# A change to a kernel

A Trainium2 kernel in raw Bass. Each change is traced through the code before it is run; then its result is given, and at the end why.

## The inputs

From the reference program:

~~~python
kernel_name = 'mk_conv_attn_hybrid_d2_conv_nhwc256_r2_33e697'
~~~

The reference program's inputs, by name, type and shape:

~~~text
x: float32 [4, 32, 32, 128]
L0_conv_W_up: float32 [512, 128]
L0_conv_conv_w: float32 [256, 1, 4]
L0_conv_conv_b: float32 [256]
L0_conv_Wq: float32 [64, 4, 4]
L0_conv_Wk: float32 [64, 4, 4]
L0_conv_Wv: float32 [64, 4, 4]
L0_conv_W_i: float32 [8, 768]
L0_conv_b_i: float32 [8]
L0_conv_W_f: float32 [8, 768]
L0_conv_b_f: float32 [8]
L0_conv_norm_w: float32 [256]
L0_conv_skip: float32 [256]
L0_conv_W_down: float32 [128, 256]
L1_attn_fc_w: float32 [128, 128]
L1_attn_fc_b: float32 [128]
L1_attn_score_w: float32 [128]
L1_ffn_Wr: float32 [128, 8]
L1_ffn_br: float32 [8]
L1_ffn_ln_g: float32 [8, 128]
L1_ffn_ln_b: float32 [8, 128]
L1_ffn_W1: float32 [8, 128, 512]
L1_ffn_b1: float32 [8, 512]
L1_ffn_W2: float32 [8, 512, 128]
L1_ffn_b2: float32 [8, 128]
~~~

## The kernel

This version passes the check below. Parts that the changes do not touch are left out, as marked.

~~~python
from contextlib import ExitStack
import concourse.bass as bass
from concourse import mybir
ALU = mybir.AluOpType
ACT = mybir.ActivationFunctionType
AX = mybir.AxisListType
F32 = mybir.dt.float32
BF16 = mybir.dt.bfloat16
I32 = mybir.dt.int32
U32 = mybir.dt.uint32
P = 128
B = 4
C = 128
S = 1024
T = S // P
N = B * P
TOK = B * S
INNER = 256
HALVES = INNER // P
NH = 8
DH = INNER // NH
HPH = NH // HALVES
DE = DH + 1
BH = B * NH
# ... lines 25 to 43 left out
def bc(ap, axis, n):
    shape = list(ap.shape)
    shape.insert(axis, n)
    return ap.unsqueeze(axis).broadcast_to(shape)
class Ring:
# ... lines 49 to 51 left out
    ORDER = ([(n, "next") for n in NEXT_X]
             + [(n, "late") for n in ("y0", "y1", "down0", "down1", "hnT", "fc", "score")]
             + [("z0", "now"), ("z1", "now")] + [(n, "next") for n in NEXT_K]
             + [("tT", "late"), ("logit", "late")] + [(n, "next") for n in NEXT_U] + [("count", "late")])
# ... lines 56 to 61 stand in the diff
        self.base["end"] = self.base["last"] + len(self.names["last"])
        assert prologue % 2 == 0 and len(self.names["first"]) % 2 == 0 and self.per % 2 == 0
    def pick(self, *stages):
        return [n for n, stage in self.ORDER if stage in stages]
    def use(self, t, name):
        kind = {0: "first", T - 1: "last", T: "end"}.get(t, "middle") if isinstance(t, int) else "middle"
        n = self.base[kind] + self.names[kind].index(name)
        return n % 2, (n // 2 + (t - 1) * (self.per // 2) if kind == "middle" else n // 2)
def block_kernel(nc, a, out):
    ctx = ExitStack()
    with ctx:
# ... lines 73 to 77 left out
        def sem(name):
            if name not in sems:
                sems[name] = ctx.enter_context(nc.semaphore(name))
            return sems[name]
        xs = nc.dram_tensor("expert_rows", [E * REGION + ROWS, XW], F32).ap()
        y2 = nc.dram_tensor("expert_out", [2 * TOK, C], F32).ap()
# ... lines 84 to 90 left out
        before = sb("before", [P, P], BF16)
        ones_b = sb("ones_b", [P, P], BF16)
        headmask = sb("headmask", [P, HPH, DE])
        pick = sb("pick", [96, NH, B], BF16)
        neghead = sb("neghead", [96, NH], BF16)
# ... lines 96 to 103 left out
        hsum = sb("hsum", [96, NH], BF16)
# ... lines 105 to 111 left out
        wgT = sb("wgT", [P, 6, 2 * NH])
        kg = sb("kg", [P, HALVES, P + 2 * NH])
        mg = sb("mg", [P, HALVES, 2 * NH])
# ... lines 115 to 129 left out
        x_tok = sb("x_tok", [P, B, T, C])
        xT = sb("xT", [C, B, S])
# ... lines 132 to 142 left out
        qT = sb("qT", [P, HALVES, B, P])
        qpT = sb("qpT", [P, HALVES, B, P])
        kT = sb("kT", [P, HALVES, B, P])
        ktok = sb("ktok", [P, B, INNER])
        vext = sb("vext", [P, B, NH, DE])
        vs = sb("vs", [P, B, NH, DE])
        gates = sb("gates", [P, 2, B, NH])
# ... lines 150 to 163 left out
        gtok = sb("gtok", [P, 2, B, NH])
# ... lines 165 to 167 left out
        KV = sb("KV", [P, HALVES * B, HPH * DE])
        KVm = sb("KVm", [P, HALVES * B, HPH * DE])
# ... lines 170 to 176 left out
        hn = sb("hn", [P, B, NH, DH])
# ... lines 178 to 229 left out
        def over(buf, lo, *shape):
            flat = buf[:] if len(buf.shape) == 2 else buf[:].rearrange(
                {3: "p a b -> p (a b)", 4: "p a b c -> p (a b c)", 5: "p a b c d -> p (a b c d)"}[len(buf.shape)])
            n = 1
            for d in shape[1:]:
                n *= d
            v = flat[0:shape[0], lo:lo + n]
            if len(shape) == 3:
                return v.rearrange("p (a b) -> p a b", a=shape[1])
            if len(shape) == 4:
                return v.rearrange("p (a b c) -> p a b c", a=shape[1], b=shape[2])
            return v
        wup_n = over(hn, 0, P, 4, C)
        wdn_n = over(hn, 4 * C, C, INNER)
        fcw_n = over(hn, 4 * C + INNER, C, C)
        bdT = over(dd, 0, P, 3, HALVES, P)
        wg_n = over(dsq, 0, 2 * NH, 3 * INNER)
        lngb_n = over(dsq, 3 * INNER, 2 * E, C)
        b1n = over(xrow, 0, E, F)
        bparts = over(xrow.bitcast(BF16), 2 * F, E, 3, C)
        past = over(qT, 0, 1, MOE_TILES, E)
        ina = over(kT, 0, 1, MOE_TILES, E)
        rowt = over(cacc, 0, 1, MOE_TILES, E)
        xin = [over(vs, 0, P, 4, SUBS, XW), over(vext, 0, P, 4, SUBS, XW)]
        hidT = [over(sz, 0, P, FK, ROWS), over(sx, 0, P, FK, ROWS)]
        yout = over(yT, 0, P, OUTS, SUBS, C)
# ... lines 256 to 263 stand in the diff
        pO = [pb(f"pO{i}", [P, 512]) for i in range(2)]
        PRO = ([f"x{i}" for i in range(8)] + ["wup", "wdn", "fcw", "bd0", "bd1", "gate", "lnT"]
               + ["gmean", "gvar", "geffx", "geffm"] + ["b1"]
               + Ring.NEXT_X + Ring.NEXT_K + Ring.NEXT_U)
        ring = Ring(len(PRO))
        def use(t, name):
            if t is None:
                n = PRO.index(name)
                return n % 2, n // 2
            return ring.use(t, name)
        def claim(eng, t, name):
            bank, n = use(t, name)
            if not (isinstance(n, int) and n == 0):
                eng.wait_ge(sem(f"general{bank}_read"), n)
            return pG[bank], sem(f"general{bank}_written")
        def arrived(eng, t, name):
            bank, n = use(t, name)
            eng.wait_ge(sem(f"general{bank}_written"), n + 1)
            return pG[bank], sem(f"general{bank}_read")
# ... lines 283 to 285 left out
        def wait_apart(eng, semaphore, value):
            eng.wait_ge(semaphore, value)
            if not isinstance(value, int):
# ... lines 289 to 298 left out
        def _(sp):
            for b in range(B):
                for h in range(2):
                    sp.dma_start(x_tok[:, b, 4 * h:4 * h + 4, :],
                                 x_d[b, 512 * h:512 * h + 512, :].rearrange("(t p) c -> p t c", p=P)
                                 ).then_inc(sem(f"x_loaded{b}{h}"), 16)
            with nc.allow_non_contiguous_dma(reason="small weights, once"):
# ... lines 306 to 318 left out
                ] + [(bif[NH * b:NH * b + NH, k:k + 1], g(("L0_conv_b_i", "L0_conv_b_f")[k], "(h a) -> h a", a=1))
                     for b in range(B) for k in range(2)]:
                    sp.dma_start(dst, src).then_inc(sem("vectors_loaded"), 16)
            sp.dma_start(w1[:, :, :], a["L1_ffn_W1"].rearrange("e d f -> d e f")).then_inc(sem("w1_loaded"), 16)
            for e in range(E):
                sp.dma_start(w2[:, e, :, :], a["L1_ffn_W2"][e].rearrange("(k p) d -> p k d", p=P)
                             ).then_inc(sem("w2_loaded"), 16)
            sp.wait_ge(sem("bparts_made"), 1)
            for k in range(3):
                sp.dma_start(b2p[k:k + 1, :, :], bparts[:, k:k + 1, :]).then_inc(sem("b2p_made"), 16)
            sp.wait_ge(sem("tails_known"), 1)
            sp.wait_ge(sem("pool_tables_made"), 1)
            for e in range(E):
                row = sp.value_load(tailrow[0:1, e:e + 1], min_val=0, max_val=E * REGION - ROWS)
                sp.dma_start(xs[bass.ds(row, ROWS), :].rearrange("(j p) c -> p j c", p=P), bc(tail[:, :], 1, SUBS)
                             ).then_inc(sem("tails_written"), 16)
            sp.dma_start(xs[E * REGION:E * REGION + ROWS, :].rearrange("(j p) c -> p j c", p=P),
                         bc(tail[:, :], 1, SUBS)).then_inc(sem("tails_written"), 16)
            sp.wait_ge(sem("tails_written"), 16 * (E + 1))
            for k in range(2):
                for b in range(B):
                    sp.wait_ge(sem(f"scattered{k}{b}"), 16 * T)
            sp.wait_ge(sem("table_made"), 1)
            def load(i, u):
                row = sp.value_load(firstrow[0:1, bass.ds(i, 1)], min_val=0, max_val=E * REGION)
                sp.dma_start(xin[u // 4][:, u % 4], xs[bass.ds(row, ROWS), :].rearrange("(j p) c -> p j c", p=P)
# ... lines 345 to 347 left out
            with sp.Fori(1, ROUNDS) as r:
                for u in range(UNROLL):
                    sp.wait_ge(sem(f"y_sent{u}"), 16 * SUBS * r)
                    load(r * UNROLL + u, u)
# ... lines 352 to 361 stand in the diff
                for dst, src in [
                    (wup_n[:, :, :], g("L0_conv_W_up", "(o p) c -> p o c", p=P)),
                    (wdn_n[:, :], g("L0_conv_W_down")),
                    (fcw_n[:, :], g("L1_attn_fc_w")),
# ... lines 366 to 368 left out
                    (wg_n[0:NH, :], g("L0_conv_W_i")),
                    (wg_n[NH:2 * NH, :], g("L0_conv_W_f")),
                ]:
                    act.dma_start(dst, src).then_inc(sem("matrices_loaded"), 16)
            for i in range(8):
                bank, read = arrived(act, None, f"x{i}")
                nc.scalar.activation(xT[:, i // 2, 512 * (i % 2):512 * (i % 2) + 512], bank[:, :],
                                     ACT.Copy).then_inc(read, 1)
            bank, read = arrived(act, None, "wup")
            nc.scalar.activation(wupT[:, :, :].rearrange("p o c -> p (o c)"), bank[:, :], ACT.Copy).then_inc(read, 1)
            bank, read = arrived(act, None, "wdn")
            nc.scalar.activation(wdnT[:, :, :].rearrange("p o c -> p (o c)"), bank[:, 0:256],
                                 ACT.Copy).then_inc(read, 1)
            bank, read = arrived(act, None, "fcw")
# ... lines 383 to 392 left out
            def xm_copy(t, src):
                for f in range(HALVES):
                    bank, read = arrived(act, src, f"xm{f}")
# ... lines 396 to 398 left out
            def qkv(t, src):
                for b in range(B):
                    bank, read = arrived(act, src, f"k{b}")
                    if b == 0 and not (isinstance(t, int) and t == 0):
                        act.wait_ge(sem("state_summed"), t)
                    nc.scalar.activation(ktok[:, b, :].rearrange("p (f c) -> p f c", f=2),
# ... lines 405 to 409 left out
                    bank, read = arrived(act, src, f"v{b}")
                    nc.scalar.activation(vext[:, b, :, 0:DH], bank[:, 0:INNER].rearrange("p (h d) -> p h d", h=NH),
                                         ACT.Copy).then_inc(read, 1)
            def qkv2(t, src):
                bank, read = arrived(act, src, "gateT")
# ... lines 415 to 424 left out
                for n, (name, dst) in enumerate([("q0", qT[:, 0]), ("q1", qT[:, 1]), ("kT0", kT[:, 0]), ("kT1", kT[:, 1])]):
                    bank, read = arrived(act, src, name)
                    nc.scalar.activation(dst.rearrange("p b i -> p (b i)"), bank[:, :], ACT.Copy,
                                         scale=DH ** -0.5 if n < 2 else 1.0).then_inc(read, 1)
            def qkv3(t, src):
# ... lines 430 to 437 left out
                bank, read = arrived(act, src, "gtok")
                if not (isinstance(t, int) and t == 0):
                    act.wait_ge(sem("norm_taken"), 2 * t)
                nc.scalar.activation(gtok[:, 0].rearrange("p b h -> p (b h)"), bank[:, 0:BH],
                                     ACT.Copy).then_inc(sem("gscale_ready"), 1)
                nc.scalar.activation(gtok[:, 1].rearrange("p b h -> p (b h)"), bank[:, BH:2 * BH],
                                     ACT.Copy).then_inc(read, 1)
            def exps(t, h):
                act.wait_ge(sem("exponents_ready"), NH * t + h + 1)
                if not (isinstance(t, int) and t == 0 and h < 2):
                    act.wait_ge(sem("weighted"), NH * t + h - 1)
                nc.scalar.activation(D[:, h % 2].rearrange("p b i -> p (b i)"), pA[h % 2][:, :], ACT.Exp
                                     ).then_inc(sem("decay_ready"), 1)
            def out_copy(t, f):
                act.wait_ge(sem("half_ready"), 2 * t + f + 1)
                if not (isinstance(t, int) and t == 0):
# ... lines 454 to 457 left out
            def attn1(t, s):
                bank, read = arrived(act, t, "hnT")
                nc.scalar.activation(hnmT[:, :, :].rearrange("p b i -> p (b i)"), bank[:, :], ACT.Copy
                                     ).then_inc(read, 1)
            def attn1b(t, s):
                bank, read = arrived(act, t, "fc")
# ... lines 464 to 468 left out
            def attn3(t, s):
                bank, read = arrived(act, t, "tT")
                nc.scalar.activation(xtT[:, :, :].rearrange("p b i -> p (b i)"), bank[:, :], ACT.Copy
                                     ).then_inc(read, 1)
            def attn4(t, s):
                act.wait_ge(sem("pex_ready"), s + 1)
                nc.scalar.activation(pex[:, :, :], pex[:, :, :], ACT.Exp).then_inc(sem("pex_exp"), 1)
# ... lines 476 to 481 left out
            def silu_z(t):
                for f in range(HALVES):
                    bank, read = arrived(act, t, f"z{f}")
                    nc.scalar.activation(sz[:, f].rearrange("p b i -> p (b i)"), bank[:, :], ACT.Silu
                                         ).then_inc(read, 1)
            def step(t):
                first, last = (isinstance(t, int) and t == 0), (isinstance(t, int) and t == T - 1)
# ... lines 489 to 497 left out
                if not first:
                    attn1(t, t - 1)
                exps(t, 6)
                if not first:
# ... lines 502 to 507 left out
                if not first:
# ... lines 509 to 542 left out
            for t in range(T):
                act.wait_ge(sem("sum_done"), t + 1)
                act.dma_start(out_d[:, t * P:(t + 1) * P, :].rearrange("b p c -> p b c"),
                              x_tok[:, :, t, :]).then_inc(sem("stored"), 16)
            act.wait_ge(sem("stored"), 16 * T)
        @block.tensor
        def _(pe):
# ... lines 550 to 562 left out
            bank, written = claim(pe, None, "wdn")
# ... lines 564 to 566 left out
            bank, written = claim(pe, None, "fcw")
            tr(bank[:, 0:C], fcw_n[:, :], ident[:, :]).then_inc(written, 1)
            pe.wait_ge(sem("bdT_made"), 6)
            for f in range(HALVES):
                bank, written = claim(pe, None, f"bd{f}")
# ... lines 572 to 574 left out
            bank, written = claim(pe, None, "gate")
# ... lines 576 to 578 left out
            bank, written = claim(pe, None, "lnT")
            pe.wait_ge(sem("vectors_loaded"), 16 * 20)
            tr(bank[:, 0:2 * E], lngb_n[:, :], ident[0:16, 0:16]).then_inc(written, 1)
            bank, written = claim(pe, None, "gmean")
            pe.wait_ge(sem("gstats_done"), B)
            mm(bank[:, 0:B], avg4[:, :], gmv[:, :, 0], start=True, stop=True).then_inc(written, 1)
            bank, written = claim(pe, None, "gvar")
            pe.wait_ge(sem("gvar_in"), 1)
            mm(bank[:, 0:B], avg4[:, :], gv[:, :], start=True, stop=True).then_inc(written, 1)
            bank, written = claim(pe, None, "geffx")
            taken(pe, None, "gate")
# ... lines 590 to 593 left out
            bank, written = claim(pe, None, "geffm")
# ... lines 595 to 597 left out
            bank, written = claim(pe, None, "b1")
# ... lines 599 to 601 left out
            def up(t, src, lo, names):
                for f in range(HALVES):
                    bank, written = claim(pe, src, names[f])
                    if isinstance(t, int):
                        rhs = xT[:, :, P * t:P * t + P]
                    else:
                        rhs = xT[:, :, bass.ds(t * P, P)]
                    mm(bank[:, :], wupT[:, lo + f, :], rhs, start=True, stop=True).then_inc(written, 1)
            def qkv(t, src):
# ... lines 611 to 613 left out
                for b in range(B):
                    bank, written = claim(pe, src, f"k{b}")
# ... lines 616 to 622 left out
                    bank, written = claim(pe, src, f"v{b}")
# ... lines 624 to 626 left out
            def qkv2(t, src):
                bank, written = claim(pe, src, "gateT")
# ... lines 629 to 631 left out
                for w, names in ((0, ("q0", "q1")), (1, ("kT0", "kT1"))):
                    for f in range(HALVES):
                        bank, written = claim(pe, src, names[f])
                        mm(bank[:, :], bd[:, w, f, :], xact[:, f].rearrange("p b i -> p (b i)"),
                           start=True, stop=True).then_inc(written, 1)
            def qkv3(t, src):
                for f in range(HALVES):
                    bank, written = claim(pe, src, f"uq{f}")
# ... lines 640 to 643 left out
                bank, written = claim(pe, src, "gtok")
# ... lines 645 to 648 left out
            def head(t, h):
                f, q = h // HPH, DH * (h % HPH)
                if not (isinstance(t, int) and t == 0 and h < 2):
                    pe.wait_ge(sem("decay_ready"), NH * t + h - 1)
                A = pA[h % 2]
                mm(A[:, :], parts[:, 0, :], bc(pick[:, h, :], 2, P), start=True, stop=False)
# ... lines 655 to 657 left out
                if not (isinstance(t, int) and t == 0 and h < 2):
                    pe.wait_ge(sem("weighted"), NH * t + h - 1)
                for b in range(B):
                    last = mm(pS[h % 2][:, P * b:P * b + P], kT[q:q + DH, f, b, :], qT[q:q + DH, f, b, :],
                              start=True, stop=True)
                last.then_inc(sem("scores_ready"), 1)
            def from_state(t, f):
                if not (isinstance(t, int) and t == 0 and f == 0):
                    pe.wait_ge(sem("half_copied"), 4 * t + 2 * f)
                for b in range(B):
                    mm(pO[b // 2][:, (b % 2) * HPH * DE:(b % 2 + 1) * HPH * DE], qpT[:, f, b, :],
                       KVm[:, f * B + b, :], start=(b % 2 == 0), stop=False, skip_group_check=True)
            def values(t, h):
                pe.wait_ge(sem("weighted"), NH * t + h + 1)
# ... lines 672 to 677 left out
            def state(t):
                pe.wait_ge(sem("vs_ready"), t + 1)
                for b in range(B):
                    bank = (pA + pS)[b]
                    for f in range(HALVES):
                        last = mm(bank[:, f * HPH * DE:(f + 1) * HPH * DE], ktok[:, b, P * f:P * f + P],
                                  vs[:, b, HPH * f:HPH * f + HPH, :].rearrange("p h d -> p (h d)"),
                                  start=True, stop=True)
                last.then_inc(sem("state_summed"), 1)
            def attn1(t, s):
                bank, written = claim(pe, t, "hnT")
                pe.wait_ge(sem("h1_ready"), B * s + B)
                for b in range(B):
                    last = tr(bank[:, P * b:P * b + P], hnm[:, b, :], ident[:, :])
                last.then_inc(written, 1)
            def attn1b(t, s):
                bank, written = claim(pe, t, "fc")
# ... lines 695 to 697 left out
            def attn2(t, s):
                bank, written = claim(pe, t, "score")
                taken(pe, t, "fc")
# ... lines 701 to 703 left out
            def attn3(t, s):
                bank, written = claim(pe, t, "tT")
# ... lines 706 to 708 left out
                last.then_inc(written, 1)
            def attn3b(t, s):
                bank, written = claim(pe, t, "logit")
                taken(pe, t, "tT")
# ... lines 713 to 720 stand in the diff
                for b in range(B):
                    for b2 in range(b + 1, B):
                        mm(bank[:, E * b2:E * b2 + E], ones_b[:, :], selb[:, b, :], start=False, stop=False,
                           skip_group_check=True)
                    last = mm(bank[:, B * E:B * E + E], ones_b[:, :], selb[:, b, :], start=False, stop=(b == B - 1),
                              skip_group_check=True)
                last.then_inc(written, 1)
            def turn_heads(t, s):
                for f in range(HALVES):
                    bank, written = claim(pe, t, f"y{f}")
                    pe.wait_ge(sem("hn_ready"), 2 * s + f + 1)
                    for b in range(B):
                        last = tr(bank[:, P * b:P * b + P],
                                  hn[:, b, HPH * f:HPH * f + HPH, :].rearrange("p h d -> p (h d)"), ident[:, :])
                    last.then_inc(written, 1)
            def down(t, s):
                for k in range(2):
                    bank, written = claim(pe, t, f"down{k}")
# ... lines 739 to 751 left out
            def begin(t):
                pe.wait_ge(sem("parts_ready"), t + 1)
                if not (isinstance(t, int) and t == 0):
                    pe.wait_ge(sem("state_taken"), HALVES * B * t)
                head(t, 0)
            def step(t):
                first, last = (isinstance(t, int) and t == 0), (isinstance(t, int) and t == T - 1)
                if first:
# ... lines 760 to 764 left out
                pe.wait_ge(sem("state_ready"), t + 1)
# ... lines 766 to 769 left out
                if not first:
# ... lines 771 to 773 left out
                if not first:
# ... lines 775 to 780 left out
                if not first:
                    attn1(t, t - 1)
                head(t, 6)
                values(t, 5)
                if not first:
                    attn1b(t, t - 1)
                head(t, 7)
                values(t, 6)
                if not first:
# ... lines 790 to 798 stand in the diff
                    attn3(t, t - 1)
                    attn3b(t, t - 1)
                if not last:
# ... lines 802 to 814 stand in the diff
            attn4(T, T - 1)
            def turn_in(r, u):
                pe.wait_ge(sem(f"rows_loaded{u}"), 16 * (r + 1))
                if not (isinstance(r, int) and r == 0 and u < 2):
# ... lines 819 to 822 left out
            def hidden(r, u):
                i = UNROLL * r + u
                pe.wait_ge(sem("inputs_ready"), i + 1)
                if not (isinstance(r, int) and r == 0 and u < 2):
# ... lines 827 to 833 left out
            def result(r, u):
                i = UNROLL * r + u
                pe.wait_ge(sem("gelu_done"), i + 1)
                if not (isinstance(r, int) and r == 0 and u < 2):
# ... lines 838 to 845 left out
            def round_(r, more):
                for u in range(UNROLL):
# ... lines 848 to 854 left out
                    elif not (isinstance(r, int) and r == 0):
# ... lines 856 to 864 left out
        def _(dve):
# ... lines 866 to 874 left out
            chain(v.memset(KV[:, :, :], 0.0))
            chain(v.memset(mhalf[:, :], -0.5))
            chain(v.memset(eones[:, :], 1.0))
            v.memset(KVm[:, :, :], 0.0).then_inc(sem("state_ready"), 1)
            for i in range(8):
                bank, n = use(None, f"x{i}")
                dve.wait_ge(sem(f"general{bank}_read"), n + 1)
                v.bn_stats(gst[:, i // 2, i % 2, :], xT[:, i // 2, 512 * (i % 2):512 * (i % 2) + 512]
# ... lines 883 to 888 left out
            for w in range(3):
                for f in range(HALVES):
                    v.tensor_tensor(bdT[:, w, f, :].rearrange("p (n d) -> p n d", d=4),
                                    block4[:, :].rearrange("p (n d) -> p n d", d=4),
                                    bc(wqkv_n[:, w, f, :], 1, 32), ALU.mult).then_inc(sem("bdT_made"), 1)
            for f in range(HALVES):
                bank, read = arrived(dve, None, f"bd{f}")
                v.tensor_copy(bd[:, :, f, :], bank[:, 0:3 * P].rearrange("p (w c) -> p w c", w=3)).then_inc(read, 1)
            bank, read = arrived(dve, None, "gate")
            v.tensor_copy(wgT[:, :, :].rearrange("p j g -> p (j g)"), bank[:, 0:96]).then_inc(read, 1)
            bank, read = arrived(dve, None, "lnT")
            v.tensor_copy(lngbT[:, :], bank[:, 0:2 * E]).then_inc(read, 1)
            bank, read = arrived(dve, None, "gmean")
# ... lines 902 to 906 left out
            bank, read = arrived(dve, None, "gvar")
            v.tensor_scalar(gr[:, :], bank[:, 0:B], GN_EPS, None, ALU.add).then_inc(read, 1)
            dve.wait_ge(sem("gr_done"), 1)
            for b in range(B):
                v.tensor_scalar(xT[:, b, :], xT[:, b, :], gm[:, b:b + 1], gr[:, b:b + 1], ALU.subtract, ALU.mult
                                ).then_inc(sem("xn_ready"), 1)
            bank, read = arrived(dve, None, "geffx")
            chain(v.tensor_copy(kg[:, 0, P:P + 16], bank[:, 0:16]))
            v.tensor_copy(kg[:, 1, 0:16], bank[:, 16:32]).then_inc(read, 1)
            bank, read = arrived(dve, None, "geffm")
# ... lines 917 to 922 left out
            bank, read = arrived(dve, None, "b1")
# ... lines 924 to 930 left out
            def halo(t, f):
                if isinstance(t, int) and t == 0:
# ... lines 933 to 945 left out
            def gate(t, src):
                taken(dve, src, "gateT")
                if isinstance(t, int) and t == 0:
                    v.memset(rcar[:, 0:1], NEG).then_inc(sem("gate_chain"), 1)
                else:
                    v.tensor_copy(rcar[:, 0:1], gc[:, 1, P - 1:P]).then_inc(sem("gate_chain"), 1)
                v.tensor_scalar(fmin[:, :], gpre[:, 1, :], 0.0, None, ALU.min
                                ).then_inc(sem("gate_chain"), 1)
                dve.wait_ge(sem("fln_done"), t + 1)
                dve.wait_ge(sem("gate_chain"), 10 * t + 2)
                v.tensor_tensor_scan(lc[:, :], fmin[:, :], fabs[:, :], lcar[:, 0:1], ALU.add, ALU.subtract
                                     ).then_inc(sem("gate_chain"), 1)
                dve.wait_ge(sem("gate_chain"), 10 * t + 3)
                v.tensor_copy(lcar[:, :], lc[:, P - 1:P]).then_inc(sem("gate_chain"), 1)
                v.tensor_tensor(gc[:, 0, :], gpre[:, 0, :], lc[:, :], ALU.subtract).then_inc(sem("g_done"), 1)
                dve.wait_ge(sem("g_done"), t + 1)
                dve.wait_ge(sem("gate_chain"), 10 * t + 4)
                v.tensor_tensor_scan(gc[:, 1, :], gc[:, 0, :], gc[:, 0, :], rcar[:, 0:1], ALU.max, ALU.max
                                     ).then_inc(sem("c_ready"), 1)
                dve.wait_ge(sem("c_ready"), t + 1)
                v.tensor_scalar(rcar[:, 1:2], gc[:, 1, P - 1:P], -1.0, None, ALU.mult).then_inc(sem("r_end_ready"), 1)
                v.tensor_tensor(fmin[:, :], lc[:, :], gc[:, 1, :], ALU.add).then_inc(sem("m_ready"), 1)
                v.tensor_copy(parts[0:BH], gc[:, :, :]).then_inc(sem("gate_chain"), 1)
                dve.wait_ge(sem("gate_chain"), 10 * t + 5)
                v.tensor_tensor(r1[:, :, :], gc[:, :, :], parts[0:BH], ALU.subtract).then_inc(sem("gate_chain"), 1)
                dve.wait_ge(sem("gate_chain"), 10 * t + 6)
                v.tensor_copy(parts[BH:2 * BH], r1[:, :, :]).then_inc(sem("gate_chain"), 1)
                v.tensor_copy(gmid[:, :, :], r1[:, :, :]).then_inc(sem("gate_chain"), 1)
                dve.wait_ge(sem("gate_chain"), 10 * t + 8)
                v.tensor_tensor(r2[:, :, :], r1[:, :, :], gmid[:, :, :], ALU.subtract).then_inc(sem("gate_chain"), 1)
                dve.wait_ge(sem("gate_chain"), 10 * t + 9)
                v.tensor_copy(parts[2 * BH:3 * BH], r2[:, :, :]).then_inc(sem("gate_chain"), 1)
                dve.wait_ge(sem("gate_chain"), 10 * t + 10)
                v.tensor_tensor(cexp[:, :, :], bc(parts[:, 1, :], 1, B), bc(ofbatch[:, :], 2, P), ALU.mult
                                ).then_inc(sem("parts_ready"), 1)
            def qprime(t, src):
                for f in range(HALVES):
                    bank, read = arrived(dve, src, f"uq{f}")
                    taken(dve, src, f"q{f}")
                    v.tensor_tensor(qpT[:, f].rearrange("p b i -> p (b i)"), qT[:, f].rearrange("p b i -> p (b i)"),
                                    bank[:, :], ALU.mult).then_inc(sem("qp_ready"), 1)
                    v.tensor_copy(decay[:, f, :], bank[:, :].rearrange("p (b i) -> p b i", b=B)[:, :, P - 1]
                                  ).then_inc(read, 1)
            def weigh(t, h):
                dve.wait_ge(sem("decay_ready"), NH * t + h + 1)
                dve.wait_ge(sem("scores_ready"), NH * t + h + 1)
                v.tensor_tensor(PT[:, h % 2].rearrange("p b i -> p (b i)"), pS[h % 2][:, :],
                                D[:, h % 2].rearrange("p b i -> p (b i)"), ALU.mult).then_inc(sem("weighted"), 1)
            def new_state(t):
                dve.wait_ge(sem("state_summed"), t + 1)
                for b in range(B):
                    for f in range(HALVES):
                        v.scalar_tensor_tensor(KV[:, f * B + b, :], KV[:, f * B + b, :], decay[:, f, b:b + 1],
                                               (pA + pS)[b][:, f * HPH * DE:(f + 1) * HPH * DE],
                                               ALU.mult, ALU.add).then_inc(sem("state_taken"), 1)
            def norm_a(t, f):
# ... lines 1002 to 1015 left out
                v.tensor_tensor(dd[:, f].rearrange("p b h d -> p (b h) d"), num.rearrange("p b h d -> p (b h) d"),
                                bc(mu[:, f].rearrange("p b h -> p (b h)"), 2, DH), ALU.subtract
                                ).then_inc(sem("norm_read"), 1)
            def norm_b(t, f):
                dve.wait_ge(sem("dsq_done"), 2 * t + f + 1)
                v.tensor_reduce(var[:, f], dsq[:, f], AX.X, ALU.add).then_inc(sem("norm_chain"), 1)
                dve.wait_ge(sem("norm_chain"), 8 * (2 * t + f) + 6)
                v.tensor_tensor(var[:, f], var[:, f], rr[:, f], ALU.mult).then_inc(sem("norm_chain"), 1)
                dve.wait_ge(sem("norm_chain"), 8 * (2 * t + f) + 7)
                v.tensor_tensor(var[:, f], var[:, f], rr[:, f], ALU.mult).then_inc(sem("norm_chain"), 1)
                dve.wait_ge(sem("norm_chain"), 8 * (2 * t + f) + 8)
                v.tensor_scalar(var[:, f], var[:, f], 1.0 / DH, LN_EPS, ALU.mult, ALU.add).then_inc(sem("var_c"), 1)
            def norm2(t, f):
# ... lines 1029 to 1031 left out
                v.tensor_tensor(hn[:, :, HPH * f:HPH * f + HPH, :], dd[:, f], bc(rr[:, f], 3, DH), ALU.mult
                                ).then_inc(sem("hn_ready"), 1)
            def gated(t, s, f):
                bank, read = arrived(dve, t, f"y{f}")
# ... lines 1036 to 1041 left out
            def row(t, b):
                if isinstance(t, int):
                    return x_tok[:, b, t, :]
                return x_tok[:, b, bass.ds(t, 1), :].rearrange("p a c -> p (a c)")
            def xtok(t, k):
                if isinstance(t, int):
                    return x_tok[:, 2 * k:2 * k + 2, t, :]
                return x_tok[:, 2 * k:2 * k + 2, bass.ds(t, 1), :].rearrange("p b a c -> p b (a c)")
            def residual(t, s):
                for k in range(2):
                    bank, read = arrived(dve, t, f"down{k}")
                    v.tensor_tensor(x1[:, 2 * k:2 * k + 2, :], xtok(s, k), bank[:, 0:2 * C].rearrange(
                        "p (b c) -> p b c", b=2), ALU.add).then_inc(read, 1)
                taken(dve, t, "down0")
                taken(dve, t, "down1")
                for b in range(B):
                    v.bn_stats(st1[:, b, :], x1[:, b, :]).then_inc(sem("residual_chain"), 1)
                for b in range(B):
                    wait_apart(dve, sem("residual_chain"), 2 * B * s + b + 1)
                    v.bn_aggr(mv1[:, b, :], st1[:, b, :]).then_inc(sem("residual_chain"), 1)
                dve.wait_ge(sem("residual_chain"), 2 * B * s + 2 * B)
                v.tensor_scalar(rs1[:, :], mv1[:, :, 1], LN_EPS, None, ALU.add).then_inc(sem("var1_ready"), 1)
            def attn1(t, s):
                dve.wait_ge(sem("rs1_ready"), s + 1)
                for b in range(B):
                    v.tensor_scalar(hnm[:, b, :], x1[:, b, :], mv1[:, b, 0:1], rs1[:, b:b + 1], ALU.subtract,
                                    ALU.mult).then_inc(sem("h1_ready"), 1)
            def attn2(t, s):
                bank, read = arrived(dve, t, "score")
# ... lines 1071 to 1075 left out
                v.tensor_tensor(wat[:, :, :], bc(esc[:, :], 1, B), bc(emax[:, :], 2, B), ALU.subtract
# ... lines 1077 to 1079 left out
            def attn3(t, s):
# ... lines 1081 to 1087 left out
                v.tensor_tensor(wat[:, :, :], wat[:, :, :], bc(wsum[:, :], 2, B), ALU.mult).then_inc(sem("softmax_chain"), 1)
# ... lines 1089 to 1104 left out
            def attn4(t, s):
                dve.wait_ge(sem("rs3_ready"), s + 1)
                for b in range(B):
                    v.tensor_scalar(xt[:, b, :], row(s, b), mv3[:, b, 0:1], rs3[:, b:b + 1], ALU.subtract,
                                    ALU.mult).then_inc(sem("xt_ready"), 1)
                v.tensor_tensor(v2[:, :], rs3[:, :], rs3[:, :], ALU.mult).then_inc(sem("variance_chain"), 1)
                dve.wait_ge(sem("variance_chain"), 2 * s + 1)
                v.tensor_tensor(v2[:, :], v2[:, :], mv3[:, :, 1], ALU.mult).then_inc(sem("variance_chain"), 1)
                dve.wait_ge(sem("variance_chain"), 2 * s + 2)
                v.tensor_scalar(v2[:, :], v2[:, :], LN_EPS, None, ALU.add).then_inc(sem("v2_ready"), 1)
            def attn5(t, s):
                bank, read = arrived(dve, t, "logit")
                v.tensor_tensor(lg[:, :, :], bank[:, 0:B * E].rearrange("p (b e) -> p b e", b=B), bc(brb[:, :], 1, B),
                                ALU.add).then_inc(read, 1)
                taken(dve, t, "logit")
                v.tensor_reduce(lmax[:, :], lg[:, :, :], AX.X, ALU.max).then_inc(sem("rank_chain"), 1)
                other = bc(lg[:, :, :], 2, E)
                own = bc(lg[:, :, :], 3, E)
                v.tensor_tensor(cmp[:, :, :, :], other, own, ALU.is_gt).then_inc(sem("rank_chain"), 1)
                v.tensor_tensor(ceq[:, :, :, :], other, own, ALU.is_equal).then_inc(sem("rank_chain"), 1)
                dve.wait_ge(sem("rank_chain"), 6 * s + 1)
                v.tensor_tensor(pex[:, :, :], lg[:, :, :], bc(lmax[:, :], 2, E), ALU.subtract
                                ).then_inc(sem("pex_ready"), 1)
                dve.wait_ge(sem("rank_chain"), 6 * s + 3)
                v.tensor_tensor(ceq[:, :, :, :].rearrange("p b e f -> p b (e f)"),
                                ceq[:, :, :, :].rearrange("p b e f -> p b (e f)"),
                                bc(lower8[:, :, :].rearrange("p e f -> p (e f)"), 1, B), ALU.mult
                                ).then_inc(sem("rank_chain"), 1)
                dve.wait_ge(sem("rank_chain"), 6 * s + 4)
                v.tensor_tensor(cmp[:, :, :, :], cmp[:, :, :, :], ceq[:, :, :, :], ALU.add).then_inc(sem("rank_chain"), 1)
                dve.wait_ge(sem("rank_chain"), 6 * s + 5)
                v.tensor_reduce(rank[:, :, :], cmp[:, :, :, :], AX.X, ALU.add).then_inc(sem("rank_chain"), 1)
                dve.wait_ge(sem("rank_chain"), 6 * s + 6)
# ... lines 1138 to 1145 stand in the diff
                v.tensor_tensor(offs[:, :], offs[:, :], bank[:, B * E:B * E + E], ALU.add).then_inc(read, 1)
                dve.wait_ge(sem("pex_exp"), s + 1)
                dve.wait_ge(sem("oh_done"), 2 * s + 2)
                v.tensor_tensor(tmpk[:, :, :, :].rearrange("p k b e -> p k (b e)"),
                                oh[:, :, :, :].rearrange("p k b e -> p k (b e)"),
                                bc(pex[:, :, :].rearrange("p b e -> p (b e)"), 1, 2), ALU.mult
# ... lines 1152 to 1158 left out
                if not (isinstance(s, int) and s == 0):
# ... lines 1160 to 1163 left out
                v.tensor_tensor(xrow[:, :, :, C].rearrange("p b k -> p k b"), wk[:, :, :], bc(wks[:, :], 1, 2),
# ... lines 1165 to 1169 left out
                for b in range(B):
                    v.tensor_scalar(xrow[:, b, :, 0:C], bc(xt[:, b, :], 1, 2), rs4[:, b:b + 1], None, ALU.mult
                                    ).then_inc(sem("row_part"), 1)
                v.tensor_tensor(tmpk[:, :, :, :].rearrange("p k b e -> p k (b e)"),
                                oh[:, :, :, :].rearrange("p k b e -> p k (b e)"),
                                bc(pos[:, :, :].rearrange("p b e -> p (b e)"), 1, 2), ALU.mult
# ... lines 1176 to 1186 left out
            gate(0, None)
            qprime(0, None)
            dve.wait_ge(sem("b2p_made"), 48)
            chain(v.tensor_copy(offs[:, :], region0[:, :]))
            def step(t):
                first, last = (isinstance(t, int) and t == 0), (isinstance(t, int) and t == T - 1)
                weigh(t, 0)
                if not first:
                    norm2(t - 1, 0)
                    norm2(t - 1, 1)
                weigh(t, 1)
                weigh(t, 2)
                if not first:
# ... lines 1200 to 1234 stand in the diff
            between(dve, step)
            for f in range(HALVES):
                norm2(T - 1, f)
            for f in range(HALVES):
# ... lines 1239 to 1244 stand in the diff
            attn5(T, T - 1)
            attn6(T, T - 1)
            taken(dve, T, "count")
            chain(v.tensor_copy(tailrow[:, :], offs[0:1, :]))
# ... lines 1249 to 1255 left out
            tile_i = bc(til[:, :], 2, E)
            chain(v.tensor_tensor(past[:, :, :], bc(tend[:, :], 1, MOE_TILES), tile_i, ALU.is_le))
# ... lines 1258 to 1260 left out
            chain(v.tensor_tensor(ina[:, :, :], bc(tbeg[:, :], 1, MOE_TILES), tile_i, ALU.is_le))
            chain(v.tensor_tensor(ina[:, :, :], ina[:, :, :], past[:, :, :], ALU.subtract))
            chain(v.tensor_tensor(rowt[:, :, :], tile_i, bc(tbeg[:, :], 1, MOE_TILES), ALU.subtract))
            chain(v.tensor_scalar(rowt[:, :, :], rowt[:, :, :], float(ROWS), None, ALU.mult))
            chain(v.tensor_tensor(rowt[:, :, :], rowt[:, :, :], bc(region0[0:1, :], 1, MOE_TILES), ALU.add))
# ... lines 1266 to 1282 left out
            def y_out(r, u):
                i = UNROLL * r + u
                dve.wait_ge(sem("result_ready"), i + 1)
                if not (isinstance(r, int) and r == 0 and u < OUTS):
# ... lines 1287 to 1291 left out
            def round_(r, more):
                packed = dve.value_load(ahead[0:1, bass.ds(r, 1)], min_val=0, max_val=E ** UNROLL - 1)
                for u in range(UNROLL):
# ... lines 1295 to 1301 left out
                    elif not (isinstance(r, int) and r == 0):
# ... lines 1303 to 1305 left out
            chain(v.tensor_tensor(digits[:, :, :], shifted, bc(power[:, :], 1, ROUNDS), ALU.mult))
# ... lines 1307 to 1313 left out
            round_(0, True)
            with dve.Fori(1, ROUNDS - 1) as r:
                round_(r, True)
# ... lines 1317 to 1327 stand in the diff
            g = nc.gpsimd
            made = [0]
            def chain(ins):
                made[0] += 1
# ... lines 1332 to 1348 left out
            chain(g.memset(headmask[:, :, :], 1.0))
            hm = headmask[:, :, :]
# ... lines 1351 to 1353 left out
            for k in range(3):
                chain(select(pick[BH * k:BH * k + BH, :, :], [[1, NH], [NH, B]], ALU.not_equal, 1.0, 0, -1))
            chain(g.memset(spread[:, :, :, :, :], 0.0))
            for f in range(HALVES):
                chain(select(spread[:, f], [[NH, B], [1, HPH], [0, DH]], ALU.not_equal, 1.0, HPH * f, -1))
# ... lines 1359 to 1363 left out
            for h in range(2, NH):
# ... lines 1365 to 1383 left out
            def values_scaled(t):
                w = gtok[:, 0].rearrange("p b h -> p (b h)")
                g.tensor_tensor(vs[:, :, :, :].rearrange("p b h d -> p (b h) d"),
                                vext[:, :, :, :].rearrange("p b h d -> p (b h) d"), bc(w, 2, DE), ALU.mult
                                ).then_inc(sem("vs_ready"), 1)
# ... lines 1389 to 1392 left out
            def rsqrt(ap, n, ready, count, done):
                pool.wait_ge(sem(ready), count)
                g.tensor_tensor(ap, ap, mhalf[:, 0:n], ALU.pow).then_inc(sem(done), 1)
            def scatter(s):
                wait_apart(pool, sem("slots_ready"), s + 1)
                wait_apart(pool, sem("row_part"), (2 + B) * (s + 1))
                for k in range(2):
                    for b in range(B):
                        g.indirect_dma_start(
                            xs, bass.IndirectOffsetOnAxis(slot[:, k, b:b + 1].bitcast(U32), 0), xrow[:, b, k, :], None
                        ).then_inc(sem(f"scattered{k}{b}"), 16)
            def late(s):
                rsqrt(rs3[:, :], B, "var3_ready", s + 1, "rs3_ready")
            def late2(s):
                pool.wait_ge(sem("v2_ready"), s + 1)
                g.tensor_tensor(rs4[:, :], v2[:, :], mhalf[:, 0:B], ALU.pow).then_inc(sem("rs4_ready"), 1)
            def head_rstd(t, f):
                rsqrt(var[:, f].rearrange("p b h -> p (b h)"), B * HPH, "var_c", 2 * t + f + 1, "rstd_ready")
# ... lines 1411 to 1419 stand in the diff
                for f in range(HALVES):
                    g.tensor_scalar(sx[:, f], xact[:, f], vecs[:, 2, f:f + 1], 0.0, ALU.mult, ALU.add
                                    ).then_inc(sem("sx_ready" if f else "sx_half"), 1)
                if not first:
# ... lines 1424 to 1436 stand in the diff
                    scatter(t - 1)
            between(pool, step)
# ... lines 1439 to 1444 stand in the diff
                for j in range(SUBS):
                    g.indirect_dma_start(
                        y2, bass.IndirectOffsetOnAxis(xin[u // 4][:, u % 4, j, C + 1:C + 2].bitcast(U32), 0),
                        yout[:, u % OUTS, j, :], None, bounds_check=2 * TOK - 1, oob_is_err=False
# ... lines 1449 to 1473 left out
~~~

## The check

Each version is built for the chip and then run in the instruction-level simulator with its race detector on. The run must end, and the outputs must be finite and agree with the reference within bounds. A version can fail by a data race, a semaphore race, a deadlock, NaN or inf, wrong values, a read of memory that it has not written, or a refusal by the build. The simulator fills memory that was never written with NaN and refuses most reads of bytes that still belong to an earlier tile.

## Change 1, to the kernel above

~~~diff
--- before.py
+++ after.py
@@ -56,6 +56,8 @@
     def __init__(self, prologue):
         self.names = {"first": self.pick("now", "next"), "middle": self.pick("now", "next", "late"),
                       "last": self.pick("now", "late"), "end": self.pick("late")}
+        self.names["last"].remove("count")
+        self.names["end"].insert(self.names["end"].index("fc") + 1, "count_before")
         self.per = len(self.names["middle"])
         self.base = {"first": prologue, "middle": prologue + len(self.names["first"])}
         self.base["last"] = self.base["middle"] + (T - 2) * self.per
@@ -256,8 +258,9 @@
         xeT = over(osb, 0, C, WBUFS, ROWS)
         w1f = [over(buf, F * i, C, F) for buf in (D, xact) for i in range(2)]
         w2f = [over(buf, F * i, P, FK * C) for buf in (PT, qpT) for i in range(2)]
-        ya = over(xT, 0, P, 4, 2 * B * C)
-        ya = ya.rearrange("p i (g c) -> p i g c", c=C)
+        ya = [over(xT, 2 * B * C * i, P, 2 * B * C) for i in range(4)]
+        ya += [over(buf, 0, P, 2 * B * C) for buf in (kT, qT, hn, ktok)]
+        ya = [buf.rearrange("p (g c) -> p g c", c=C) for buf in ya]
         pG = [pb(f"pG{i}", [P, 512]) for i in range(2)]
         pA = [pb(f"pA{i}", [P, 512]) for i in range(2)]
         pS = [pb(f"pS{i}", [P, 512]) for i in range(2)]
@@ -352,10 +355,8 @@
             for u in range(UNROLL):
                 sp.wait_ge(sem(f"y_sent{u}"), 16 * SUBS * ROUNDS)
             for t in range(T):
-                if t >= 4:
-                    sp.wait_ge(sem("sum_done"), t - 3)
-                sp.dma_start(ya[:, t % 4], y2.rearrange("(kb t p) c -> t p kb c", kb=2 * B, p=P)[t]
-                             ).then_inc(sem(f"y_loaded{t % 4}"), 16)
+                sp.dma_start(ya[t], y2.rearrange("(kb t p) c -> t p kb c", kb=2 * B, p=P)[t]
+                             ).then_inc(sem(f"y_loaded{t}"), 16)
         @block.scalar
         def _(act):
             with nc.allow_non_contiguous_dma(reason="small weights, once"):
@@ -713,8 +714,8 @@
                 for b in range(B):
                     last = mm(bank[:, E * b:E * b + E], xtT[:, b, :], wr[:, :], start=True, stop=True)
                 last.then_inc(written, 1)
-            def attn4(t, s):
-                bank, written = claim(pe, t, "count")
+            def attn4(t, s, name="count"):
+                bank, written = claim(pe, t, name)
                 pe.wait_ge(sem("sel_ready"), s + 1)
                 mm(bank[:, 0:B * E], before[:, :], selb[:, :, :].rearrange("p b e -> p (b e)"), start=True,
                    stop=False, skip_group_check=True)
@@ -790,9 +791,9 @@
                     attn2(t, t - 1)
                 up(t, t, 2, ("z0", "z1"))
                 values(t, 7)
-                pe.wait_ge(sem("decay_ready"), NH * t + NH)
-                state(t)
                 if not last:
+                    pe.wait_ge(sem("decay_ready"), NH * t + NH)
+                    state(t)
                     qkv(t + 1, t)
                     qkv2(t + 1, t)
                 if not first:
@@ -802,13 +803,14 @@
                     qkv3(t + 1, t)
                 if not last:
                     begin(t + 1)
-                if not first:
+                if not first and not last:
                     attn4(t, t - 1)
             between(pe, step)
             turn_heads(T, T - 1)
             down(T, T - 1)
             attn1(T, T - 1)
             attn1b(T, T - 1)
+            attn4(T, T - 2, "count_before")
             attn2(T, T - 1)
             attn3(T, T - 1)
             attn3b(T, T - 1)
@@ -1138,8 +1140,8 @@
                 for k in range(2):
                     v.tensor_scalar(oh[:, k], rank[:, :, :], float(k), None, ALU.is_equal).then_inc(sem("oh_done"), 1)
                 v.tensor_scalar(selb[:, :, :], rank[:, :, :], 1.5, None, ALU.is_lt).then_inc(sem("sel_ready"), 1)
-            def attn6(t, s):
-                bank, read = arrived(dve, t, "count")
+            def attn6(t, s, name="count"):
+                bank, read = arrived(dve, t, name)
                 v.tensor_tensor(pos[:, :, :], bank[:, 0:B * E].rearrange("p (b e) -> p b e", b=B),
                                 bc(offs[:, :], 1, B), ALU.add).then_inc(sem("route_chain"), 1)
                 dve.wait_ge(sem("route_chain"), 7 * s + 1)
@@ -1200,35 +1202,39 @@
                     gated(t, t - 1, 0)
                     gated(t, t - 1, 1)
                 weigh(t, 3)
-                if not first:
-                    residual(t, t - 1)
-                weigh(t, 4)
                 if not last:
                     conv(t + 1, t, [0])
                     halo(t + 2, 0)
+                if not first:
+                    residual(t, t - 1)
+                weigh(t, 4)
                 weigh(t, 5)
+                if not first:
+                    attn1(t, t - 1)
                 if not last:
                     conv(t + 1, t, [1])
                     halo(t + 2, 1)
-                if not first:
-                    attn1(t, t - 1)
                 weigh(t, 6)
                 norm_a(t, 0)
                 weigh(t, 7)
                 if not first:
                     attn2(t, t - 1)
                 norm_b(t, 0)
-                new_state(t)
+                if not last:
+                    new_state(t)
                 norm_a(t, 1)
                 if not first:
                     attn3(t, t - 1)
+                if last:
+                    norm_b(t, 1)
                     attn4(t, t - 1)
-                if not last:
-                    gate(t + 1, t)
+                    return
+                if not first:
+                    attn4(t, t - 1)
+                gate(t + 1, t)
                 if not first:
                     attn5(t, t - 1)
-                if not last:
-                    qprime(t + 1, t)
+                qprime(t + 1, t)
                 norm_b(t, 1)
                 if not first:
                     attn6(t, t - 1)
@@ -1239,6 +1245,8 @@
                 gated(T, T - 1, f)
             residual(T, T - 1)
             attn1(T, T - 1)
+            attn5(T, T - 2)
+            attn6(T, T - 2, "count_before")
             attn2(T, T - 1)
             attn3(T, T - 1)
             attn4(T, T - 1)
@@ -1317,11 +1325,11 @@
             round_(ROUNDS - 1, False)
             y_out(ROUNDS - 1, UNROLL - 1)
             for t in range(T):
-                dve.wait_ge(sem(f"y_loaded{t % 4}"), 16 * (t // 4 + 1))
-                v.tensor_tensor(x_tok[:, :, t, :], x_tok[:, :, t, :], ya[:, t % 4, 0:B], ALU.add
+                dve.wait_ge(sem(f"y_loaded{t}"), 16)
+                v.tensor_tensor(x_tok[:, :, t, :], x_tok[:, :, t, :], ya[t][:, 0:B], ALU.add
                                 ).then_inc(sem("sum_a"), 1)
                 dve.wait_ge(sem("sum_a"), t + 1)
-                v.tensor_tensor(x_tok[:, :, t, :], x_tok[:, :, t, :], ya[:, t % 4, B:2 * B], ALU.add
+                v.tensor_tensor(x_tok[:, :, t, :], x_tok[:, :, t, :], ya[t][:, B:2 * B], ALU.add
                                 ).then_inc(sem("sum_done"), 1)
         @block.gpsimd
         def _(pool):
@@ -1411,9 +1419,10 @@
             def row_rstd(s):
                 rsqrt(rs1[:, :], B, "var1_ready", s + 1, "rs1_ready")
             def step(t):
-                first = isinstance(t, int) and t == 0
-                pool.wait_ge(sem("gscale_ready"), t + 1)
-                values_scaled(t)
+                first, last = (isinstance(t, int) and t == 0), (isinstance(t, int) and t == T - 1)
+                if not last:
+                    pool.wait_ge(sem("gscale_ready"), t + 1)
+                    values_scaled(t)
                 wait_apart(pool, sem("xact_ready"), 2 * t + 2)
                 if not first:
                     wait_apart(pool, sem("y_ready"), 2 * t)
@@ -1424,13 +1433,19 @@
                     row_rstd(t - 1)
                 square(t, 0)
                 head_rstd(t, 0)
-                pool.wait_ge(sem("state_taken"), B * HALVES * (t + 1))
-                g.tensor_tensor(KVm[:, :, :], KV[:, :, :],
-                                bc(headmask[:, :, :].rearrange("p h d -> p (h d)"), 1, HALVES * B),
-                                ALU.mult).then_inc(sem("state_ready"), 1)
+                if not last:
+                    pool.wait_ge(sem("state_taken"), B * HALVES * (t + 1))
+                    g.tensor_tensor(KVm[:, :, :], KV[:, :, :],
+                                    bc(headmask[:, :, :].rearrange("p h d -> p (h d)"), 1, HALVES * B),
+                                    ALU.mult).then_inc(sem("state_ready"), 1)
                 square(t, 1)
                 if not first:
                     late(t - 1)
+                if last:
+                    head_rstd(t, 1)
+                    late2(t - 1)
+                    return
+                if not first:
                     late2(t - 1)
                 head_rstd(t, 1)
                 if not first:
@@ -1439,6 +1454,7 @@
             row_rstd(T - 1)
             late(T - 1)
             late2(T - 1)
+            scatter(T - 2)
             scatter(T - 1)
             def send(r, u):
                 wait_apart(pool, sem("y_weighted"), UNROLL * r + u + 1)
~~~

### Trace

1. The diff, hunk by hunk.
 - Ring: "last" loses "count". "end" gains "count_before" after "fc".
 - `ya` becomes eight views: four over xT, then kT, qT, hn and ktok.
 - SP: eight y loads with semaphores `y_loaded0..7` and no `sum_done` wait.
 - PE `attn4` takes a name. In the last step, `state` with its `decay_ready` wait and `attn4` go. After the loop, `attn4(T, T - 2, "count_before")` is added.
 - DVE `attn6` takes a name.
 - DVE step: conv and halo move before residual, and attn1 moves before conv [1]. `new_state` is skipped in the last step, which returns after `attn4`.
 - DVE tail: adds `attn5(T, T - 2)` and `attn6(T, T - 2, "count_before")`.
 - DVE final sums read `ya[t]`.
 - Pool: the last step skips `values_scaled` and KVm, and returns before `scatter(t - 1)`. The tail adds `scatter(T - 2)`.

2. Ring totals. "last" is now y0, y1, down0, down1, hnT, fc, score, z0, z1, tT, logit, which is 11 names. "end" is y0, y1, down0, down1, hnT, fc, count_before, score, tT, logit, count, also 11. The old sum was 12 + 10 = 22 and the new one is 11 + 11 = 22, so anything after the end sees the same total. `self.per` comes from "middle", which is untouched. The base of "end" becomes odd, but `n % 2` and `n // 2` still count earlier uses of a bank correctly for integer t.

3. Sizes of `ya`. Each view needs 2*B*C = 1024 words. xT has 4*1024 = 4096, kT and qT 2*4*128 = 1024, hn 4*8*32 = 1024, ktok 4*256 = 1024. All fit. The first DMA still follows `y_sent{u}` at 16 * SUBS * ROUNDS. The sends behind it wait for `y_weighted`, hence for DVE and PE work after the tables in qT and kT and after the last readers of hn. Eight loads to eight places need no reuse wait, so dropping `sum_done` closes. Each semaphore gets one DMA and one wait at 16, which is the full count the Trainium skill's DMA page asks for.

4. Removed state work, with T = 8. ACT's `state_summed` wait is at t, at most 7, and state(0..6) gives 7. `begin(7)` waits `state_taken` at 8*7 = 56, and new_state(0..6) gives 56. PE waits `state_ready` at t + 1 = 8, and the initial memset plus seven KVm products give 8. PE's `vs_ready` wait is only inside `state`. Pool skips `gscale_ready` at 8, and an unneeded increment hurts nothing. These counts close.

5. Is the dropped `decay_ready` wait needed in the last step? It guarded pA against ACT's exp read. `values(t, 7)` waits `weighted` at NH*t + 8, and `weigh(t, 7)` waits `decay_ready` at NH*t + 8, so PE is already behind that read.

6. DVE reorder. conv [0] now comes before residual, and its own lines are omitted. The printed lines do not settle every bank wait there. Nothing printed contradicts the new order.

7. Who consumes each name of the last step? Let L be `base["last"]`. It is even, because the constructor asserts even pieces. logit sits at L + 10: bank 0, n = (L + 10)/2. PE's step(7) still runs `attn3(t, t - 1)` and `attn3b(t, t - 1)`, so it claims (7, "logit") and increments general0_written. The reader should be DVE's `attn5`. The last DVE step is now
 `attn3(t, t - 1)`, `norm_b(t, 1)`, `attn4(t, t - 1)`, `return`,
 so attn5(7, 6) is never issued.

8. Does `attn5(T, T - 2)` in the tail stand in for it? Its first line is `bank, read = arrived(dve, t, "logit")` with t = T = 8. That resolves to the "end" logit: base L + 11, index 9, so n = L + 20, bank 0, use (L + 20)/2. It does not name (7, "logit"). Unlike attn6, attn5 was given no other name. So it waits for general0_written at (L + 20)/2 + 1, a write PE makes only in `attn3b(T, T - 1)`.

9. Even before that, PE reaches `turn_heads(T, T - 1)`.
 - y0 is at L + 11, bank 1, and claims after use L + 9, tT, which ACT's attn3 reads. It passes.
 - y1 is at L + 12, bank 0. `claim` waits `general0_read` at (L + 12)/2 = (L + 10)/2 + 1, which includes the read of (7, "logit").
 - Other bank-0 readers cannot supply that increment. The next bank-0 names are y1, down1 (L + 14) and fc (L + 16), and each reader first waits for a write that PE has not made.

10. What does DVE do meanwhile? After `between(dve, step)` it runs norm2 twice, `gated(T, T - 1, 0)`, then `gated(T, T - 1, 1)`. The last begins with `arrived(dve, t, "y1")`, so it waits general0_written at (L + 12)/2 + 1. Only PE's y1 transposes give that, and PE is held on the missing read. DVE's attn5 comes later on the same in-order queue, after residual and attn1. PE waits for DVE and DVE waits for PE, whatever the timing.

11. Could the order be rescued by ACT or Pool? ACT reads hnT, fc, tT and z names in the printed lines and never logit. Pool cannot touch PSUM, by the Trainium skill's PSUM page. Neither increments general0_read for (7, "logit").

12. Pool tail. `scatter(T - 2)` waits for `slots_ready` at T - 1, which depends on attn6(T, T - 2). It would be stranded too, but behind the same stop.

13. Weighing. Storage, state counters and ring total close. The only certain fault on every schedule is the last-step logit bank that nobody releases: PE stands at the claim of y1, and DVE at its arrival. No data error is forced earlier by the printed lines, and the operands are legal. The forecast is a deadlock as the tail begins.

Verdict before the run: it deadlocks (chance of passing: 3 in 100).

### Result

The version deadlocked.

~~~text
DeadlockException: Deadlock detected!
simulate(): machine quiescent with 14 timeline(s) still parked — deadlock:
  Core 0: DVE waits for PE, PE waits for DVE.
  The program has branches, so an instruction said to be still to come may never run.
  Core 0: DVE is stuck at I-3541 (EventSemaphore, just before kernel.py:1040): general0_written (Sem150) is 125 and must be >= 126. PE I-2090 (Matmult, kernel.py:734) would add 1, but comes 4 instructions after I-2086, where PE is stuck; 4 more instructions would add to it.
  Cor
~~~

## Trying a fix

Steps 7 to 10 found it. DVE's wait for `general0_written` at 126 is y1, use 125; PE, at I-2086 (its own line is cut off), needs the (7, "logit") read. A repair must issue `attn5(T - 1, T - 2)` before `gated`; the tail keeps the deferral.

~~~diff
--- before.py
+++ after.py
@@ -1242,9 +1242,9 @@
             for f in range(HALVES):
                 norm2(T - 1, f)
+            attn5(T - 1, T - 2)
             for f in range(HALVES):
                 gated(T, T - 1, f)
             residual(T, T - 1)
             attn1(T, T - 1)
-            attn5(T, T - 2)
             attn6(T, T - 2, "count_before")
             attn2(T, T - 1)
~~~

`attn5(T - 1, T - 2)` waits for 125, already reached, and its read lets PE claim y1. DVE had passed both `norm2` calls before the stop. `sel_ready` reaches 7 before PE's "count_before", and `selb` is rewritten only after `attn6` has read that bank. The tail was never run: the late `scatter(T - 2)` and Pool's rewrite of `rs4` could hide a race, but the printed orders and counts close, so a pass is likelier. Chance of passing: 80 in 100.

The patched version passed the check.

The run confirms that the moved call, on the last step's bank use, cures the wait, and the tail after it runs; the patched version was not run on a chip. It gives up the slot after `attn1(T, T - 1)`. "must issue `attn5(T - 1, T - 2)` before `gated`" is too strong: only `gated(T, T - 1, 1)` meets the wait. "The tail was never run" is too broad: DVE had passed `gated(T, T - 1, 0)` as well as both `norm2` calls, so only the part behind the stop was untried. "the printed orders and counts close" partly guessed at left-out lines of `attn6`.

## Why change 1 failed

The deciding rule is in the code: `claim` waits for every earlier read of its bank, so a filled bank use needs its own reader, placed on the reader's queue ahead of any wait that is met only after that bank's next claim. Before the change, `attn5(t, t - 1)` ran inside the last step and read the logit there, ahead of both `gated` calls of the tail. The wait cycle is in the program, so a chip would hang too (not run).

The trace in hindsight. The forecast was right. Steps 7 to 10 decided it, and they hold.

Recounted without a fault: 22 names in "last" plus "end", 56 for `state_taken`, 8 for `state_ready`.

Step 6 rests on left-out `conv` and `halo` lines. Step 3's ordering of the y loads behind the last readers of the reused buffers also leans on left-out lines. The deadlock does not settle step 3. The patched version keeps both edits, and its pass supports them in the simulator. Step 12's stranded `scatter(T - 2)` was only a consequence of the stop: the patched version leaves it behind `late2(T - 1)` and passes.

To carry over. When a consumer of a rotating PSUM bank is moved out of a loop step, check that it still names the bank use its producer filled, and that on its own queue it comes before any wait that is met only after that bank's next claim.
